# A change to a kernel

A Trainium2 kernel in raw Bass. Each change is traced through the code before it is run; then its result is given, and at the end why.

## The kernel

This version passes the check below. Parts that the changes do not touch are left out, as marked.

~~~python
from contextlib import ExitStack
import concourse.bass as bass
from concourse import mybir
P = 128
F32 = mybir.dt.float32
F32R = mybir.dt.float32r
BF16 = mybir.dt.bfloat16
I32 = mybir.dt.int32
I16 = mybir.dt.int16
ALU = mybir.AluOpType
ACT = mybir.ActivationFunctionType
AX = mybir.AxisListType
# ... lines 13 to 15 left out
def gnn_moe_kernel(nc, x, src, dst, gnn_W, gnn_b_w, gnn_a, gnn_b_a, Wg, bg, W1, b1, W2, b2, out):
    N, D = x.shape
    E = src.shape[0]
    KT = D // P
    NT = -(-N // P)
    LAST = N - (NT - 1) * P
    NTN = NT * P
# ... lines 23 to 29 left out
    HD = D // 2
# ... lines 31 to 33 left out
    NX, F = W1.shape[0], W1.shape[2]
    HF = F // P
    ITEMS = 2 * NT
    TILES = (2 * N + NX * (P - 1)) // P
    ROUNDS = -(-TILES // 4)
    ROUNDS_MIN = -(-(-(-2 * N // P)) // 4)
    YR = 4
    LAG = YR + 2
    table = nc.dram_tensor("node_table", [NTN, ROW], F32).ap()
    xn_table = nc.dram_tensor("xn_table", [NTN, D], F32).ap()
    result = nc.dram_tensor("result", [NTN + P, D], F32).ap()
    with ExitStack() as ctx:
        def sb(name, shape, dt):
            return ctx.enter_context(nc.sbuf_tensor(name, shape, dt))
        def sem(name):
            return ctx.enter_context(nc.semaphore(name))
        rden = sb("rden", [P, NT], F32)
        ident = sb("ident", [P, P], F32)
        stats = sb("stats", [P, 2, 2, 6], F32)
# ... lines 53 to 65 left out
        def sg(name, shape, dt, into=None):
            top[0] += size(shape, dt)
            return (into or ctx).enter_context(nc.sbuf_tensor(name, shape, dt))
# ... lines 69 to 91 left out
        S = sg("S", [P, SR + 1, GC, P], F32, early)
        bw_b = sg("bw_b", [P, D], F32, early)
# ... lines 94 to 101 left out
        xT = sg("xT", [P, 2, 2, KT, 2 * P], F32R, early)
        Wb = sg("Wb", [P, 2, KT, D], F32R, early)
        Wf = sg("Wf", [P, KT, D], F32, early)
        junk = sg("junk", [P, 4, D], F32, early)
        edge_i = sg("edge_i", [P, 2, CJ, P], I32, early)
        edge_f = sg("edge_f", [P, 2, CJ, P], F32, early)
# ... lines 108 to 114 stand in the diff
        hot = ctx.enter_context(ExitStack())
        before_hot = top[0]
        hot_r = sg("hot_r", [P, ITEMS, P], BF16, hot)
        hot_t = sg("hot_t", [P, ITEMS, TILES], BF16, hot)
        hot_v = sg("hot_v", [P, 2, ITEMS, TILES], BF16, hot)
# ... lines 120 to 126 stand in the diff
        rounds = sg("rounds", [1, 2], I32)
        expert_of = sg("expert_of", [1, 4 * ROUNDS + 4], I32)
        src_row = sg("src_row", [P, 4 * ROUNDS + 1], I32)
        dst_row = sg("dst_row", [P, 4 * ROUNDS + 1], I32)
# ... lines 131 to 137 stand in the diff
            return sg(name, shape, dt, routing)
        Wg_sb = sr("Wg_sb", [P, KT, NX], F32)
        bg_c = sr("bg_c", [NX, 1], F32)
        count_i = sr("count_i", [P, P], I32)
        count = sr("count", [P, P], F32)
        count_b = sr("count_b", [P, P], BF16)
        part_i = sr("part_i", [P, 1], I32)
        part1 = sr("part1", [P, 1], F32)
        beyond = sr("beyond", [P, TILES], F32)
        beyond_i = sr("beyond_i", [P, TILES], I32)
        valid = sr("valid", [P, 2, NT], F32)
        below = sr("below", [P, P], F32)
        all_1 = sr("all_1", [P, P], F32)
        prob = sr("prob", [P, 2, NT], F32)
        score = sr("score", [P, NT, NX], F32)
        pr = sr("pr", [P, NT, NX], F32)
        pick = sr("pick", [P, NT, NX], F32)
        red = sr("red", [P, NT], F32)
        choice = sr("choice", [P, NX, 2, NT], F32)
        rank = sr("rank", [P, NX, ITEMS], F32)
        zeros = sr("zeros", [P, NX * ITEMS], F32)
        per = sr("per", [P, 7, NX], F32)
        per_i = sr("per_i", [P, NX], I32)
        pos = sr("pos", [P, ITEMS], F32)
        pos_i = sr("pos_i", [P, 3, ITEMS], I32)
        pos_f = sr("pos_f", [P, 2, ITEMS], F32)
        prob_b = sr("prob_b", [P, 3, ITEMS], BF16)
        prob_r = sr("prob_r", [P, 2, ITEMS], F32)
# ... lines 166 to 171 stand in the diff
        logT = sg("logT", [NX, 2, 2 * P], F32, transposed)
        transposed.close()
        top[0] = before_xnT
        hot_p = sr("hot_p", [P, 3, ITEMS, TILES], BF16)
# ... lines 176 to 192 stand in the diff
        ps_h = [[ps[4], ps[5]], [ps[6], ps[7]]]
        ps_edge = ps_h[1]
        ps_d = [ps[3], ps[2], ps[4], ps[5], ps[7]]
        assert 4 * len(ps_d) - 4 <= NT - 2 and NT <= 4 * len(ps_d)
        ps_agg = pair[0:3]
        ps_logT = [ps[6], ps[7]]
        ps_logit, ps_sum, ps_inv, ps_share = ps[4], ps[5], ps[6], ps[7]
        ps_x, ps_hT, ps_hid, ps_y = ps[0], ps[1], [ps[2], ps[3]], [ps[4], ps[5]]
        def halves(ap):
            return ap.rearrange("p (a d) -> p a d", a=2)
        def features(t):
            return acc[:, bass.ds(t, 1), :, 0:HD].rearrange("p t a d -> p (t a) d")
        ld_x = [[sem(f"ld_x{s}{j}") for j in range(2)] for s in range(2)]
        ld_W, ld_edge, ld_par = sem("ld_W"), sem("ld_edge"), sem("ld_par")
        pads, ident_ok, ids_ok, zeros_ok = sem("pads"), sem("ident_ok"), sem("ids_ok"), sem("zeros_ok")
        dv = sem("dv_setup")
        W_hi, W_ok, cst_ok, edges_f, edges_ps, edges_ok = (sem(n) for n in (
            "W_hi", "W_ok", "cst_ok", "edges_f", "edges_ps", "edges_ok"))
        mm_ps, win_ok, mm_ok = sem("mm_ps"), sem("win_ok"), sem("mm_ok")
        stats_ok, std_ok, rstd_ok, xn_ok = (sem(n) for n in ("stats_ok", "std_ok", "rstd_ok", "xn_ok"))
        xT_ps, xT_hi, xT_lo = sem("xT_ps"), sem("xT_hi"), sem("xT_lo")
        h_ps, row_ok, d_ps, d_ok = (sem(n) for n in ("h_ps", "row_ok", "d_ps", "d_ok"))
        dot_ok, s_ok, s_dst_ok = sem("dot_ok"), sem("s_ok"), sem("s_dst_ok")
        st_row = [[sem(f"st_row{s}{j}") for j in range(2)] for s in range(2)]
        idx_ok = sem("idx_ok")
        got = [sem(f"got{r}") for r in range(RING)]
        exp_ok = sem("exp_ok")
        max_ok = [sem("max_ok0"), sem("max_ok1")]
        S_ok, agg_ok = sem("S_ok"), sem("agg_ok")
        xexp_ok, xmax_ok, xS_ok, xagg_ok = (sem(n) for n in ("xexp_ok", "xmax_ok", "xS_ok", "xagg_ok"))
        acc_ok, added, xadded = sem("acc_ok"), sem("added"), sem("xadded")
        ld_x2 = [[sem(f"ld_x2_{s}{j}") for j in range(2)] for s in range(2)]
        st_xn = [[sem(f"st_xn_{s}{j}") for j in range(2)] for s in range(2)]
        ld_b = sem("ld_b")
        ld_late, ld_W1, ld_W2 = sem("ld_late"), sem("ld_W1"), sem("ld_W2")
        x1_ok, stats2_ok, aggr2_ok, std2_ok, rstd2_ok, xn2_ok = (sem(n) for n in (
            "x1_ok", "stats2_ok", "aggr2_ok", "std2_ok", "rstd2_ok", "xn2_ok"))
        xnT_ps, xnT_ok, logT_ps, logT_ok, logit_ps = (sem(n) for n in (
            "xnT_ps", "xnT_ok", "logT_ps", "logT_ok", "logit_ps"))
        shift_ok, exp2_ok, cnt_ok, cnt_ps = sem("shift_ok"), sem("exp2_ok"), sem("cnt_ok"), sem("cnt_ps")
# ... lines 233 to 245 stand in the diff
        def expert_in(eng, reg):
            return nc.s_assert_within(eng.snap(reg), 0, NX - 1,
                                      skip_runtime_bounds_check_because="the table's words are built so")
        def over_steps(eng, step):
            for u in range(4):
# ... lines 251 to 256 left out
        def over_tiles(eng, regs, step):
# ... lines 258 to 265 left out
            n_rounds = rounds_in(eng)
            with eng.Fori(2, n_rounds) as b:
                some(4 * b, 4, 4)
            if regs:
                experts(eng, regs[0:3], 4 * n_rounds)
            for k in range(2):
# ... lines 272 to 277 stand in the diff
            more = nc.s_assert_within(eng.snap(reg) & 7, 0, ROUNDS - ROUNDS_MIN,
                                      skip_runtime_bounds_check_because="so many items there are")
            return eng.snap(more + ROUNDS_MIN)
        def window_words(eng, regs, i, back=0):
            eng.load(regs, window[0:1, bass.ds(RING * i + BACK - back, len(regs))])
        def field(word, shift, mask, most):
            return nc.s_assert_within((word >> shift) & mask if shift else word & mask, 0, most,
                                      skip_runtime_bounds_check_because="the table's words are built so")
        def tile_in(word):
            return field(word, 0, 31, NT - 1)
        def extra_in(word):
            return field(word, 5, 31, NT - 1)
        def before_in(word):
            return field(word, 10, 4095, NG * NT)
        def tile_of(value):
            return nc.s_assert_within(value, 0, NT - 1, skip_runtime_bounds_check_because="a tile of the window")
        block = ctx.enter_context(nc.Block())
        @block.sync
        def _(sp):
# ... lines 297 to 344 left out
            with sp.Fori(0, NX) as e:
                sp.wait_ge(agg_ok, NG // (NX + 1) * e + 1)
                sp.dma_start(W1_e[:, bass.ds(e, 1), :, :].rearrange("p e k f -> p (e k) f"),
                             W1.rearrange("e (k p) f -> p e k f", p=P)[:, bass.ds(e, 1)]
                             .rearrange("p e k f -> p (e k) f")).then_inc(ld_W1, 16)
                sp.dma_start(W2_e[:, bass.ds(e, 1), :, :].rearrange("p e k d -> p (e k) d"),
                             W2.rearrange("e (k p) d -> p e k d", p=P)[:, bass.ds(e, 1)]
                             .rearrange("p e k d -> p (e k) d")).then_inc(ld_W2, 16)
# ... lines 353 to 358 left out
            def store_xn(u, s):
                for j in range(2):
                    sp.wait_ge(xn2_ok, 2 * u + j + 1)
                    sp.dma_start(xn_table[bass.ds((2 * u + j) * P, P), :], xn[:, s, j, :]).then_inc(st_xn[s][j], 16)
            def x_step(u, s, last=False):
                for j in range(2):
                    sp.wait_ge(x1_ok, 2 * u + j + 1)
                    load_x2(u + 2, s, j, last and j == 1)
                sp.dma_start(halves(result[bass.ds(2 * u * P, P), :]), features(2 * u)).then_inc(st_x1, 16)
# ... lines 368 to 376 left out
                    x_step(2 * i + s, s)
            x_step(NT // 2 - 4, 0)
            x_step(NT // 2 - 3, 1, last=True)
            for s in range(2):
                u = NT // 2 - 2 + s
# ... lines 382 to 394 stand in the diff
        def _(pool):
            nc.gpsimd.memset(edge_i[:, 0, :, :], 0)
            nc.gpsimd.memset(edge_i[:, 1, :, :], 4095).then_inc(pads, 1)
            nc.gpsimd.memset(ident[:, :], 0.0).then_inc(zeros_ok, 1)
            pool.wait_ge(zeros_ok, 1)
            nc.gpsimd.affine_select(out=ident[:, :], in_=ident[:, :], compare_op=ALU.not_equal, fill=1.0, base=0,
                                    pattern=[[-1, P]], channel_multiplier=1).then_inc(ident_ok, 1)
            nc.gpsimd.memset(rows[:, 0:2, :, ONE:ONE + 1], 1.0)
            nc.gpsimd.memset(rows[:, 0:2, :, ROW - 1:ROW], 0.0).then_inc(pads, 1)
            nc.gpsimd.iota(node_id[:, :], pattern=[[1, NTN]], base=0, channel_multiplier=0)
            nc.gpsimd.memset(acc[:, :, :, :], 0.0).then_inc(ids_ok, 1)
            def copy_idx(g, r):
                nc.gpsimd.tensor_copy(idx[:, r, :], srcT[:, bass.ds(GC * g, GC)]).then_inc(idx_ok, 1)
            def gather(g, r, last=False):
                pool.wait_ge(idx_ok, g + 1)
                if not (isinstance(g, int) and g < RING):
# ... lines 411 to 413 left out
                for c in range(GC):
                    nc.gpsimd.indirect_dma_start(
                        out=rows[:, r, c, :], out_offset=None, in_=table,
                        in_offset=bass.IndirectOffsetOnAxis(ap=idx[:, r, c:c + 1], axis=0)).then_inc(got[r], 16)
# ... lines 418 to 427 left out
                for r in range(RING):
                    gather(RING * i + r, r)
            for r in range(RING):
                gather(NG - RING + r, r, last=r == RING - 1)
# ... lines 432 to 437 stand in the diff
            nc.gpsimd.memset(below[:, :], 1.0)
            nc.gpsimd.memset(expert_of[:, :], 0)
            nc.gpsimd.memset(src_row[:, TILES:4 * ROUNDS + 1], 0)
            nc.gpsimd.iota(dst_row[:, TILES:4 * ROUNDS + 1], pattern=[[0, 4 * ROUNDS + 1 - TILES]], base=NTN,
                           channel_multiplier=1)
            if TILES < 4 * ROUNDS:
                nc.gpsimd.memset(share[:, TILES:4 * ROUNDS], 0.0)
            nc.gpsimd.memset(valid[:, :, :], 1.0).then_inc(consts_ok, 1)
            pool.wait_ge(consts_ok, 1)
            nc.gpsimd.affine_select(out=below[:, :], in_=below[:, :], compare_op=ALU.is_gt, fill=0.0, base=0,
                                    pattern=[[1, P]], channel_multiplier=-1)
# ... lines 449 to 482 stand in the diff
                        out=xg[:, r, :], out_offset=None, in_=xn_table,
                        in_offset=bass.IndirectOffsetOnAxis(ap=gi[:, r, :], axis=0)).then_inc(got_x[r], 16)
                    if has_add:
                        wait_to_add()
                    if not (peeled and i + 1 < YR):
                        pool.wait_ge(x_ps, i + 2 - YR)
                    copy_gi(i + 1, (r + 1) % YR)
# ... lines 490 to 503 stand in the diff
                for r in range(YR):
                    row_step(YR * b + r, r)
            for k in range(LAG):
                row_step(YR * n_rounds + k, k % YR, has_gather=False)
        @block.tensor
        def _(pe):
            regs = [pe.alloc_register(f"pe_window{k}") for k in range(RING)]
# ... lines 511 to 515 left out
            def transposes(u, s):
                for j in range(2):
                    pe.wait_ge(xn_ok, 2 * u + j + 1)
                    for k in range(KT):
# ... lines 520 to 522 left out
            def products(u, s, first):
                pe.wait_ge(xT_lo, u + 1)
                three = [(0, 0), (1, 0), (0, 1)]
# ... lines 526 to 575 left out
            def group(g, r, i):
# ... lines 577 to 580 left out
                word = pe.snap(regs[r])
# ... lines 582 to 599 left out
            def normal_T(u, s):
                for j in range(2):
                    pe.wait_ge(xn2_ok, 2 * u + j + 1)
# ... lines 603 to 621 left out
            def route_step(u, s):
                peeled = isinstance(u, int)
# ... lines 624 to 634 left out
            pe.matmul(ps_sum[:, 0:NX], below[:, :], per[:, 0, :], start=True, stop=True)
            pe.matmul(ps_sum[:, NX:2 * NX], all_1[:, :], per[:, 0, :], start=True, stop=True).then_inc(cnt_ps, 1)
            pe.wait_ge(hot_ok, 1)
            for v in range(2):
                for t in range(ITEMS):
                    m = pe.matmul(ps_inv[:, v * TILES:(v + 1) * TILES], hot_r[:, t, :], hot_v[:, v, t, :],
                                  start=(t == 0), stop=(t == ITEMS - 1))
            m.then_inc(inv_ps, 1)
            for v in range(3):
                pe.wait_ge(hot_ok, 2 + v)
                for t in range(ITEMS):
                    m = pe.matmul(ps_share[:, 0:TILES], hot_r[:, t, :], hot_p[:, v, t, :],
                                  start=(t == 0 and v == 0), stop=(t == ITEMS - 1 and v == 2))
            m.then_inc(inv_ps, 1)
# ... lines 649 to 696 stand in the diff
        def _(act):
            regs = [act.alloc_register(f"act_window{k}") for k in range(RING + 1)]
            def std_of(u, s):
                act.wait_ge(stats_ok, u + 1)
                nc.scalar.activation(std[:, s, :], mv[:, s, :, 1], ACT.Sqrt, bias=eps[:, :]).then_inc(std_ok, 1)
            def high_xT(u, s):
                act.wait_ge(xT_ps, u + 1)
                if not (isinstance(u, int) and u < 2):
                    act.wait_ge(h_ps, 2 * u - 2)
                for b in range(2):
                    m = nc.scalar.activation(xT[:, s, 0, 2 * b:2 * b + 2, :].rearrange("p k n -> p (k n)"),
                                             psT[s][b][:, :], ACT.Copy)
                m.then_inc(xT_hi, 1)
            def normal(u, s):
                for j in range(2):
                    act.wait_ge(rstd_ok, 4 * u + 4)
                    if not (isinstance(u, int) and u < 2):
# ... lines 714 to 719 left out
            nc.scalar.activation(Wb[:, 0, :, :], Wf[:, :, :], ACT.Copy).then_inc(W_hi, 1)
# ... lines 721 to 734 left out
            for b in range(len(ps_d)):
                act.wait_ge(d_ps, b + 1)
                n = min(4, NT - 4 * b) * P
                nc.scalar.activation(sdst_b[:, 4 * b * P:4 * b * P + n], ps_d[b][:, 0:n], ACT.Copy).then_inc(d_ok, 1)
# ... lines 739 to 745 left out
            def extras(r):
                word = act.snap(regs[r])
# ... lines 748 to 771 left out
            def xn_of(u, s):
                act.wait_ge(rstd2_ok, 2 * u + 2)
                for j in range(2):
                    if not (isinstance(u, int) and u < 2):
                        if j == 0:
                            act.wait_ge(xnT_ps, u - 1)
                        act.wait_ge(st_xn[s][j], 16 * (u // 2) if isinstance(u, int) else u * 8 - 8 * s)
                    nc.scalar.activation(halves(xn[:, s, j, :]), features(2 * u + j), ACT.Identity,
                                         bias=shift[:, s, j:j + 1], scale=rstd[:, s, j:j + 1]).then_inc(xn2_ok, 1)
            def xnT_of(u, s):
                act.wait_ge(xnT_ps, u + 1)
                if not (isinstance(u, int) and u < 2):
                    act.wait_ge(logT_ps, u - 1)
                for j in range(2):
                    m = nc.scalar.activation(xnT[:, s, :, j, :], psT[s][j].rearrange("p (k n) -> p k n", k=KT), ACT.Copy)
                m.then_inc(xnT_ok, 1)
            def logT_of(u, s):
                act.wait_ge(logT_ps, u + 1)
                if not (isinstance(u, int) and u < 2):
# ... lines 791 to 800 stand in the diff
                    std2_of(u + 1, 1 - s)
                if not (peeled and u >= NT // 2):
                    xn_of(u, s)
                if not (peeled and (u < 1 or u > NT // 2)):
# ... lines 805 to 830 stand in the diff
            def tile_step(i, n, _, __, parts):
                s, peeled = i % 2, isinstance(n, int)
                new, mid, old = parts
                if old:
# ... lines 835 to 846 stand in the diff
                        act.wait_ge(hidT_ps, n - 2)
                    nc.scalar.activation(act_h[:, 1 - s, :], hid[:, 1 - s, :], ACT.Gelu_apprx_tanh).then_inc(gelu_ok, 1)
                if not (peeled and n < 3):
                    share_of(n - 3, (i - 3) % YR)
            nc.scalar.activation(spare[:, 2:3], eps[:, :], ACT.Gelu_apprx_tanh)
            act.wait_ge(routed, 1)
# ... lines 853 to 859 stand in the diff
        def _(dve):
            regs = [dve.alloc_register(f"dve_window{k}") for k in range(RING + BACK)]
            n_dv = [0]
            def link(ins):
                n_dv[0] += 1
                ins.then_inc(dv, 1)
                dve.wait_ge(dv, n_dv[0])
# ... lines 867 to 870 left out
            def normal(u, s):
                for j in range(2):
                    dve.wait_ge(ld_x[s][j], 16 * (u // 2 + 1) if isinstance(u, int) else u * 8 + 16 - 8 * s)
# ... lines 874 to 879 left out
            def rstd_of(u, s):
# ... lines 881 to 885 left out
                nc.vector.scalar_tensor_tensor(out=shift[:, s, :], in0=mv[:, s, :, 0], scalar=-1.0, in1=rstd[:, s, :],
                                               op0=ALU.mult, op1=ALU.mult).then_inc(rstd_ok, 1)
# ... lines 888 to 895 left out
            def node_rows(u, s, i):
                for j in range(2):
# ... lines 898 to 900 left out
                    nc.vector.tensor_tensor(halves(rows[:, s, j, 0:2 * HALF])[:, :, 0:HD], halves(ps_h[s][j]),
                                            halves(bw_b[:, :]), ALU.add).then_inc(row_ok, 1)
# ... lines 903 to 914 left out
                nc.vector.tensor_copy(s_dst[:, bass.ds(2 * u, 2)], s_dot[:, s, 1, :]).then_inc(s_dst_ok, 1)
# ... lines 916 to 920 left out
            nc.vector.tensor_tensor(Wb[:, 1, :, :], Wf[:, :, :], Wb[:, 0, :, :].bitcast(F32), ALU.subtract).then_inc(W_ok, 1)
# ... lines 922 to 924 left out
            nc.vector.tensor_scalar(cst2[:, 1:2], ba_b[:, :], SLOPE, None, ALU.mult).then_inc(cst_ok, 1)
# ... lines 926 to 966 left out
            nc.vector.scalar_tensor_tensor(out=window[:, :], in0=win_w[:, 1, :], scalar=1024.0, in1=win_w[:, 0, :],
                                           op0=ALU.mult, op1=ALU.add).then_inc(win_ok, 2)
# ... lines 969 to 977 left out
            def add(q, tile, count):
                a = acc[:, bass.ds(tile, 1), :, :].rearrange("p t a d -> p (t a) d")
                nc.vector.tensor_tensor(a, a, ps_agg[q][:, :, 0:HALF], ALU.add).then_inc(count, 1)
# ... lines 981 to 1008 left out
            def step_of_group(g, r, i, first=False, words=None):
                words_at = r + BACK
                word = lambda back: dve.snap(regs[words_at - back])
# ... lines 1012 to 1054 left out
            def x1_of(u, s):
                for j in range(2):
                    a = features(2 * u + j)
                    dve.wait_ge(ld_x2[s][j], 16 * (u // 2 + 1) if isinstance(u, int) else u * 8 + 16 - 8 * s)
                    nc.vector.scalar_tensor_tensor(out=a, in0=a, scalar=rden[:, bass.ds(2 * u + j, 1)],
                                                   in1=halves(x_in[:, s, j, :]), op0=ALU.mult, op1=ALU.add).then_inc(x1_ok, 1)
                dve.wait_ge(x1_ok, 2 * u + 2)
# ... lines 1062 to 1073 left out
            def normal2(u, s):
                dve.wait_ge(std2_ok, u + 1)
                if not (isinstance(u, int) and u < 2):
                    dve.wait_ge(xn2_ok, 2 * u - 2)
                nc.vector.reciprocal(rstd[:, s, :], std[:, s, :]).then_inc(rstd2_ok, 1)
                dve.wait_ge(rstd2_ok, 2 * u + 1)
                nc.vector.scalar_tensor_tensor(out=shift[:, s, :], in0=mv[:, s, :, 0], scalar=-1.0, in1=rstd[:, s, :],
                                               op0=ALU.mult, op1=ALU.mult).then_inc(rstd2_ok, 1)
# ... lines 1082 to 1104 left out
            V.tensor_tensor(score[:, :, :], logit, bc_t(red[:, :]), ALU.subtract).then_inc(shift_ok, 1)
# ... lines 1106 to 1125 left out
            V.tensor_reduce(per[:, 0, :], by_item, AX.X, ALU.add).then_inc(cnt_ok, 1)
# ... lines 1127 to 1131 left out
            link(V.tensor_single_scalar(per_i[:, :], ps_sum[:, NX:2 * NX], float(P - 1), ALU.add))
            link(V.tensor_single_scalar(per_i[:, :], per_i[:, :], P.bit_length() - 1, ALU.arith_shift_right))
            link(V.tensor_copy(per[:, 2, :], per_i[:, :]))
            link(V.tensor_tensor_scan(per[:, 3, :], per[:, 2, :], zeros[:, 0:NX], 0.0, ALU.add, ALU.add))
            link(V.tensor_tensor(per[:, 5, :], per[:, 3, :], per[:, 2, :], ALU.subtract))
            link(V.scalar_tensor_tensor(out=per[:, 4, :], in0=per[:, 5, :], scalar=float(P), in1=ps_sum[:, 0:NX],
                                        op0=ALU.mult, op1=ALU.add))
            link(V.scalar_tensor_tensor(out=per[:, 6, :], in0=per[:, 4, :], scalar=-1.0, in1=per[:, 1, :],
                                        op0=ALU.add, op1=ALU.subtract))
            link(V.tensor_tensor(rank[:, :, :], rank[:, :, :], per[:, 6, :].unsqueeze(2).to_broadcast([P, NX, ITEMS]),
                                 ALU.add))
            link(V.tensor_tensor(rank[:, :, :], rank[:, :, :], by_item, ALU.mult))
            link(V.tensor_reduce(pos[:, :], rank[:, :, :].rearrange("p e i -> p i e"), AX.X, ALU.add))
            vflat = valid[:, :, :].rearrange("p c t -> p (c t)")
            link(V.scalar_tensor_tensor(out=pos[:, :], in0=vflat, scalar=float(TILES * P), in1=pos[:, :],
                                        op0=ALU.mult, op1=ALU.add))
            link(V.tensor_single_scalar(pos_i[:, 0, :], pos[:, :], -float(TILES * P), ALU.add))
# ... lines 1149 to 1155 stand in the diff
            dve.wait_ge(xnT_ps, NT // 2)
            tile_id = count_b[:, 0:TILES].unsqueeze(1).to_broadcast([P, ITEMS, TILES])
            V.tensor_tensor(hot_r[:, :, :], pos_f[:, 1, :].unsqueeze(2).to_broadcast([P, ITEMS, P]),
                            count_b[:, :].unsqueeze(1).to_broadcast([P, ITEMS, P]), ALU.is_equal)
            link(V.tensor_tensor(hot_t[:, :, :], pos_f[:, 0, :].unsqueeze(2).to_broadcast([P, ITEMS, TILES]),
                                 tile_id, ALU.is_equal))
            V.tensor_scalar(hot_v[:, 0, :, :], hot_t[:, :, :], part1[:, :], None, ALU.mult)
            V.tensor_tensor(hot_v[:, 1, :, :], hot_t[:, :, :],
                            count[:, 1:ITEMS + 1].unsqueeze(2).to_broadcast([P, ITEMS, TILES]), ALU.mult)\
# ... lines 1165 to 1167 left out
            link(V.tensor_tensor(prob_r[:, 0, :], prob_f, prob_b[:, 0, :], ALU.subtract))
            link(V.tensor_copy(prob_b[:, 1, :], prob_r[:, 0, :]))
            link(V.tensor_tensor(prob_r[:, 1, :], prob_r[:, 0, :], prob_b[:, 1, :], ALU.subtract))
# ... lines 1171 to 1176 left out
            link(V.tensor_tensor(ends[:, :, :], per[0:1, 3, :].unsqueeze(1).to_broadcast([1, TILES, NX]),
                                 count[0:1, 0:TILES].unsqueeze(2).to_broadcast([1, TILES, NX]), ALU.is_le))
            link(V.tensor_reduce(end_n[:, :], ends[:, :, :], AX.X, ALU.add))
            link(V.tensor_single_scalar(rounds[:, 1:2], per[0:1, 3, NX - 1:NX], 3.0 - 4 * ROUNDS_MIN, ALU.add))
            V.tensor_single_scalar(rounds[:, 0:1], rounds[:, 1:2], 2, ALU.arith_shift_right)
            V.tensor_single_scalar(expert_of[:, 2:TILES + 2], end_n[:, :], float(NX - 1), ALU.min)
            dve.wait_ge(inv_ps, 1)
            link(V.tensor_copy(inv[:, 0:2, :].rearrange("p v t -> p (v t)"), ps_inv[:, 0:2 * TILES]))
            link(V.scalar_tensor_tensor(out=inv[:, 2, :], in0=inv[:, 1, :], scalar=float(P), in1=inv[:, 0, :],
                                        op0=ALU.mult, op1=ALU.add))
            link(V.tensor_single_scalar(inv[:, 2, :], inv[:, 2, :], -float(P + 1), ALU.add))
            link(V.tensor_single_scalar(inv[:, 0, :], inv[:, 2, :], float(NTN), ALU.is_ge))
            link(V.scalar_tensor_tensor(out=inv[:, 0, :], in0=inv[:, 0, :], scalar=-float(NTN), in1=inv[:, 2, :],
                                        op0=ALU.mult, op1=ALU.add))
            link(V.tensor_single_scalar(inv[:, 0, :], inv[:, 0, :], 0.0, ALU.max))
            V.tensor_copy(src_row[:, 0:TILES], inv[:, 0, :])
            link(V.tensor_single_scalar(inv[:, 1, :], inv[:, 2, :], 0.0, ALU.is_lt))
            link(V.tensor_tensor(inv[:, 1, :], inv[:, 1, :], beyond[:, :], ALU.mult))
            link(V.tensor_tensor(dst_row[:, 0:TILES], inv[:, 0, :], inv[:, 1, :], ALU.add))
# ... lines 1196 to 1214 stand in the diff
                        dve.wait_ge(gelu_ok, n - 2)
                    dve.wait_ge(hid_ps, n)
                    nc.vector.tensor_tensor(hid[:, 1 - s, :], ps_hid[1 - s][:, 0:F],
                                            b1_b[:, bass.ds(e, 1), :].rearrange("p e f -> p (e f)"), ALU.add)\
                        .then_inc(hid_ok, 1)
                if old:
                    e = expert_in(dve, e_old)
                    if not (peeled and n < 4):
                        dve.wait_ge(y_ok, n - 3)
                    dve.wait_ge(y_ps, n - 1)
                    nc.vector.tensor_tensor(y_b[:, s, :], ps_y[s][:, :],
                                            b2_b[:, bass.ds(e, 1), :].rearrange("p e d -> p (e d)"), ALU.add)\
                        .then_inc(yb_ok, 1)
# ... lines 1228 to 1249 left out
~~~

## The check

Each version is built for the chip and then run in the instruction-level simulator with its race detector on. The run must end, and the outputs must be finite and agree with the reference within bounds. A version can fail by a data race, a semaphore race, a deadlock, NaN or inf, wrong values, a read of memory that it has not written, or a refusal by the build. The simulator fills memory that was never written with NaN and refuses most reads of bytes that still belong to an earlier tile.

## Change 1, to the kernel above

~~~diff
--- before.py
+++ after.py
@@ -108,7 +108,6 @@
         region3 = region2 + max(top[0] - region2, NX * (KT * F + HF * D) * 4)
         early.close()
         top[0] = 0
-        W1_hi = sg("W1_hi", [P, NX, KT, F], F32R)
         xg = sg("xg", [P, YR, D], F32)
         gi = sg("gi", [P, YR, 1], I32)
         si = sg("si", [P, YR, 1], I32)
@@ -120,7 +119,7 @@
         assert top[0] <= region1
         hot.close()
         top[0] = before_hot
-        xgT = sg("xgT", [P, 2, 2, KT * P], F32R)
+        xgT = sg("xgT", [P, 2, KT * P], F32)
         hid = sg("hid", [P, 2, F], F32)
         act_h = sg("act_h", [P, 2, F], F32)
         reach("gap1", region1)
@@ -131,7 +130,7 @@
         share = sg("share", [P, 4 * ROUNDS], F32)
         b1_b = sg("b1_b", [P, NX, F], F32)
         b2_b = sg("b2_b", [P, NX, D], F32)
-        W2_hi = sg("W2_hi", [P, NX, HF, D], F32R)
+        need = sg("need", [1, 4 * ROUNDS], I32)
         routing = ctx.enter_context(ExitStack())
         before_routing = top[0]
         def sr(name, shape, dt):
@@ -166,6 +165,12 @@
         inv = sr("inv", [P, 3, TILES], F32)
         ends = sr("ends", [1, TILES, NX], F32)
         end_n = sr("end_n", [1, TILES], F32)
+        begun = sr("begun", [1, 4 * ROUNDS, NX], F32)
+        first = sr("first", [1, 4 * ROUNDS], F32)
+        turn = sr("turn", [1, YR], I32)
+        adds_i = sr("adds_i", [1, 4 * ROUNDS, YR], I32)
+        adds_f = sr("adds_f", [1, 4 * ROUNDS, YR], F32)
+        place_i = sr("place_i", [1, YR], I32)
         transposed = ctx.enter_context(ExitStack())
         before_xnT = top[0]
         xnT = sg("xnT", [P, 2, KT, 2, P], F32, transposed)
@@ -176,17 +181,13 @@
         assert top[0] <= region2
         routing.close()
         top[0] = before_routing
-        hidT = sg("hidT", [P, 2, 2, HF * P], F32R)
+        hidT = sg("hidT", [P, 2, HF * P], F32)
         y_b = sg("y_b", [P, 2, D], F32)
         y = sg("y", [P, YR, D], F32)
         reach("gap2", region2)
-        whole = ctx.enter_context(ExitStack())
-        W1_e = sg("W1_e", [P, NX, KT, F], F32, whole)
-        W2_e = sg("W2_e", [P, NX, HF, D], F32, whole)
+        W1_e = sg("W1_e", [P, NX, KT, F], F32)
+        W2_e = sg("W2_e", [P, NX, HF, D], F32)
         assert top[0] <= region3
-        whole.close()
-        W1_lo = sg("W1_lo", [P, NX, KT, F], F32R)
-        W2_lo = sg("W2_lo", [P, NX, HF, D], F32R)
         pair = [ctx.enter_context(nc.psum_tensor(f"ps{i}", [P, 2, 512], F32)) for i in range(4)]
         ps = [pair[i // 2][:, i % 2, :] for i in range(8)]
         psT = [[ps[2 * s], ps[2 * s + 1]] for s in range(2)]
@@ -233,13 +234,12 @@
         hot_ok, inv_ps, routed = sem("hot_ok"), sem("inv_ps"), sem("routed")
         consts_ok, share_ok = sem("consts_ok"), sem("share_ok")
         st_x1 = sem("st_x1")
-        W1_hi_ok, W2_hi_ok, W1_lo_ok, W2_lo_ok = (sem(n) for n in ("W1_hi_ok", "W2_hi_ok", "W1_lo_ok", "W2_lo_ok"))
         gi_ok, si_ok = sem("gi_ok"), sem("si_ok")
         got_x = [sem(f"got_x{r}") for r in range(YR)]
-        put_y = sem("put_y")
-        x_ps, x_hi, x_lo, hid_ps, hid_ok, gelu_ok, hidT_ps, hidT_hi, hidT_lo, y_ps, yb_ok, y_ok = (sem(n) for n in (
-            "x_ps", "x_hi", "x_lo", "hid_ps", "hid_ok", "gelu_ok", "hidT_ps", "hidT_hi", "hidT_lo", "y_ps", "yb_ok",
-            "y_ok"))
+        put_y = [sem(f"put_y{r}") for r in range(YR)]
+        need_ok, add_free = sem("need_ok"), sem("add_free")
+        x_ps, x_ok, hid_ps, hid_ok, gelu_ok, hidT_ps, hidT_ok, y_ps, yb_ok, y_ok = (sem(n) for n in (
+            "x_ps", "x_ok", "hid_ps", "hid_ok", "gelu_ok", "hidT_ps", "hidT_ok", "y_ps", "yb_ok", "y_ok"))
         st_out = sem("st_out")
         def experts(eng, regs, i):
             eng.load(regs, expert_of[0:1, bass.ds(i, len(regs))])
@@ -272,6 +272,8 @@
                 step(k, 4 * n_rounds + k, regs[k + 1] if regs else None, regs[k] if regs else None,
                      (False, k == 0, True))
             return n_rounds
+        def slot_count(m, r):
+            return 16 * (m // YR) + 16 if isinstance(m, int) else 4 * (m - r % YR) + 16
         def rounds_in(eng):
             reg = eng.alloc_register("rounds")
             eng.load([reg], rounds[0:1, 0:1])
@@ -382,13 +384,14 @@
                 store_xn(u, s)
             for t in [2 * u + 1 for u in range(NT // 2 - 2)] + list(range(NT - 4, NT)):
                 sp.dma_start(halves(result[t * P:(t + 1) * P, :]), features(t)).then_inc(st_x1, 16)
-            sp.dma_start(result[NTN:NTN + P, :].rearrange("p (a d) -> p a d", a=2), features(NT - 1)).then_inc(st_x1, 16)
             sp.dma_start(b1_b[:, :, :].rearrange("p e f -> p (e f)"),
                          b1.rearrange("e f -> (e f)").partition_broadcast(P)).then_inc(ld_b, 16)
             sp.dma_start(b2_b[:, :, :].rearrange("p e d -> p (e d)"),
                          b2.rearrange("e d -> (e d)").partition_broadcast(P)).then_inc(ld_b, 16)
             sp.wait_ge(routed, 1)
-            sp.wait_ge(put_y, 16 * 4 * rounds_in(sp))
+            n_rounds = rounds_in(sp)
+            for r in range(YR):
+                sp.wait_ge(put_y[r], 16 * n_rounds + 16)
             sp.dma_start(out[0:N // 2, :], result[0:N // 2, :]).then_inc(st_out, 16)
             sp.wait_ge(st_out, 32)
         @block.gpsimd
@@ -432,6 +435,9 @@
             pool.wait_ge(acc_ok, 1)
             nc.gpsimd.iota(count_i[:, :], pattern=[[1, P]], base=0, channel_multiplier=0)
             nc.gpsimd.iota(part_i[:, :], pattern=[[0, 1]], base=1, channel_multiplier=1)
+            nc.gpsimd.iota(turn[:, :], pattern=[[-1, YR]], base=YR - 1, channel_multiplier=0)
+            for r in range(YR):
+                nc.gpsimd.memset(place_i[:, r:r + 1], 16 ** r)
             nc.gpsimd.iota(beyond_i[:, :], pattern=[[0, TILES]], base=NTN, channel_multiplier=1)
             nc.gpsimd.memset(all_1[:, :], 1.0)
             nc.gpsimd.memset(zeros[:, :], 0.0)
@@ -449,34 +455,38 @@
             nc.gpsimd.affine_select(out=valid[:, :, :], in_=valid[:, :, :], compare_op=ALU.is_ge, fill=0.0,
                                     base=N - 1, pattern=[[0, 2], [-P, NT]], channel_multiplier=-1)\
                 .then_inc(consts_ok, 1)
-            for e in range(NX):
-                pool.wait_ge(W2_hi_ok, e + 1)
-                nc.gpsimd.tensor_tensor(W2_lo[:, e, :, :], W2_e[:, e, :, :], W2_hi[:, e, :, :].bitcast(F32),
-                                        ALU.subtract).then_inc(W2_lo_ok, 1)
-            for e in range(NX):
-                pool.wait_ge(W1_hi_ok, e + 1)
-                nc.gpsimd.tensor_tensor(W1_lo[:, e, :, :], W1_e[:, e, :, :], W1_hi[:, e, :, :].bitcast(F32),
-                                        ALU.subtract).then_inc(W1_lo_ok, 1)
             def copy_gi(i, r):
                 nc.gpsimd.tensor_copy(gi[:, r, :], src_row[:, bass.ds(i, 1)]).then_inc(gi_ok, 1)
             def copy_si(i, r):
                 nc.gpsimd.tensor_copy(si[:, r, :], dst_row[:, bass.ds(i, 1)]).then_inc(si_ok, 1)
+            words = [pool.alloc_register(f"pool_need{k}") for k in range(YR)]
+            def needs(i):
+                pool.load(words, need[0:1, bass.ds(i, YR)])
+            def adds_needed(k):
+                word = pool.snap(words[k])
+                return [pool.snap((place & 240) + 16) for place in (word << 4, word, word >> 4, word >> 8)]
             def row_step(i, r, has_gather=True):
                 peeled = isinstance(i, int)
                 has_add = not (peeled and i < LAG)
                 def wait_to_add():
+                    counts = adds_needed((r - LAG) % YR)
                     pool.wait_ge(y_ok, i - LAG + 1)
-                    if not (peeled and i < LAG + 1):
-                        pool.wait_ge(put_y, 16 * (i - LAG))
+                    for k in range(YR):
+                        pool.wait_ge(put_y[k], counts[k])
+                    pool.sem_inc(add_free, 1)
                 if has_gather:
                     pool.wait_ge(gi_ok, i + 1)
                     if not (peeled and i < YR):
                         pool.wait_ge(x_ps, i + 1 - YR)
                 if has_add:
-                    pool.wait_ge(si_ok, i - LAG + 1)
+                    if (r - LAG) % YR == 0:
+                        needs(i - LAG)
                     if not has_gather:
                         wait_to_add()
+                    pool.wait_ge(si_ok, i - LAG + 1)
                 if not (peeled and i + 1 < LAG):
+                    if not (peeled and i + 1 - LAG < YR):
+                        pool.wait_ge(put_y[(r + 1 - LAG) % YR], slot_count(i + 1 - LAG, r + 1 - LAG))
                     copy_si(i + 1 - LAG, (r + 1 - LAG) % YR)
                 if has_gather:
                     nc.gpsimd.indirect_dma_start(
@@ -490,14 +500,23 @@
                 if has_add:
                     nc.gpsimd.indirect_dma_start(
                         out=result, out_offset=bass.IndirectOffsetOnAxis(ap=si[:, (r - LAG) % YR, :], axis=0),
-                        in_=y[:, (r - LAG) % YR, :], in_offset=None, compute_op=ALU.add).then_inc(put_y, 16)
+                        in_=y[:, (r - LAG) % YR, :], in_offset=None, compute_op=ALU.add)\
+                        .then_inc(put_y[(r - LAG) % YR], 16)
+            pool.wait_ge(x1_ok, NT)
+            for r in range(YR):
+                q = P // YR
+                nc.gpsimd.dma_start(result[NTN + r * q:NTN + (r + 1) * q, :].rearrange("p (a d) -> p a d", a=2),
+                                    features(NT - 1)[r * q:(r + 1) * q]).then_inc(put_y[r], 16)
             pool.wait_ge(routed, 1)
             for s in range(2):
                 for j in range(2):
                     pool.wait_ge(st_xn[s][j], 16 * NT // 4)
-            pool.wait_ge(st_x1, 16 * (NT + 1))
+            pool.wait_ge(st_x1, 16 * NT)
             copy_gi(0, 0)
-            for i in range(2 * YR):
+            for i in range(LAG):
+                row_step(i, i % YR)
+            pool.wait_ge(need_ok, 1)
+            for i in range(LAG, 2 * YR):
                 row_step(i, i % YR)
             n_rounds = rounds_in(pool)
             with pool.Fori(2, n_rounds) as b:
@@ -649,48 +668,45 @@
             def tile_step(i, n, e_mid, e_old, parts):
                 s, r, peeled = i % 2, i % YR, isinstance(n, int)
                 new, mid, old = parts
-                three = [(0, 0), (1, 0), (0, 1)]
                 if old:
                     pe.wait_ge(gelu_ok, n - 1)
                     if not (peeled and n < 3):
-                        pe.wait_ge(hidT_lo, n - 2)
+                        pe.wait_ge(hidT_ok, n - 2)
                     for k in range(HF):
                         m = pe.transpose(ps_hT[:, k * P:(k + 1) * P], act_h[:, s, k * P:(k + 1) * P], ident[:, :])
                     m.then_inc(hidT_ps, 1)
                 if new:
                     pe.wait_ge(got_x[r], tile_count(n, i))
                     if not (peeled and n < 1):
-                        pe.wait_ge(x_lo, n)
+                        pe.wait_ge(x_ok, n)
                     for k in range(KT):
                         m = pe.transpose(ps_x[:, k * P:(k + 1) * P], xg[:, r, k * P:(k + 1) * P], ident[:, :])
                     m.then_inc(x_ps, 1)
                 if mid:
                     e = expert_in(pe, e_mid)
-                    pe.wait_ge(x_lo, n)
+                    pe.wait_ge(x_ok, n)
                     if not (peeled and n < 3):
                         pe.wait_ge(hid_ok, n - 2)
                     for k in range(KT):
-                        for a, b in three:
-                            m = pe.matmul(ps_hid[1 - s][:, 0:F], xgT[:, 1 - s, a, k * P:(k + 1) * P],
-                                          (W1_hi, W1_lo)[b][:, bass.ds(e, 1), k, :].rearrange("p e f -> p (e f)"),
-                                          start=(k == 0 and (a, b) == (0, 0)), stop=(k == KT - 1 and b == 1))
+                        m = pe.matmul(ps_hid[1 - s][:, 0:F], xgT[:, 1 - s, k * P:(k + 1) * P],
+                                      W1_e[:, bass.ds(e, 1), k, :].rearrange("p e f -> p (e f)"),
+                                      start=(k == 0), stop=(k == KT - 1))
                     m.then_inc(hid_ps, 1)
                 if old:
                     e = expert_in(pe, e_old)
-                    pe.wait_ge(hidT_lo, n - 1)
+                    pe.wait_ge(hidT_ok, n - 1)
                     if not (peeled and n < 4):
                         pe.wait_ge(yb_ok, n - 3)
                     for k in range(HF):
-                        for a, b in three:
-                            m = pe.matmul(ps_y[s][:, :], hidT[:, s, a, k * P:(k + 1) * P],
-                                          (W2_hi, W2_lo)[b][:, bass.ds(e, 1), k, :].rearrange("p e d -> p (e d)"),
-                                          start=(k == 0 and (a, b) == (0, 0)), stop=(k == HF - 1 and b == 1))
+                        m = pe.matmul(ps_y[s][:, :], hidT[:, s, k * P:(k + 1) * P],
+                                      W2_e[:, bass.ds(e, 1), k, :].rearrange("p e d -> p (e d)"),
+                                      start=(k == 0), stop=(k == HF - 1))
                     m.then_inc(y_ps, 1)
             def tile_count(n, i):
                 return 16 * (n // YR + 1) if isinstance(n, int) else 4 * (n - i % YR) + 16
             pe.wait_ge(routed, 1)
-            pe.wait_ge(W1_lo_ok, NX)
-            pe.wait_ge(W2_lo_ok, NX)
+            pe.wait_ge(ld_W1, 16 * NX)
+            pe.wait_ge(ld_W2, 16 * NX)
             pe_experts = [pe.alloc_register(f"pe_expert{k}") for k in range(5)]
             over_tiles(pe, pe_experts, tile_step)
         @block.scalar
@@ -791,10 +807,6 @@
                     act.wait_ge(logit_ps, u - 1)
                 nc.scalar.activation(logT[:, s, :], ps_logT[s][0:NX, 0:2 * P], ACT.Identity, bias=bg_c[:, :])\
                     .then_inc(logT_ok, 1)
-            def high_W2(e):
-                nc.scalar.activation(W2_hi[:, bass.ds(e, 1), :, :].rearrange("p e k d -> p (e k d)"),
-                                     W2_e[:, bass.ds(e, 1), :, :].rearrange("p e k d -> p (e k d)"),
-                                     ACT.Copy).then_inc(W2_hi_ok, 1)
             def route_step(u, s):
                 peeled = isinstance(u, int)
                 if not (peeled and u >= NT // 2 - 1):
@@ -805,26 +817,15 @@
                     xnT_of(u - 1, 1 - s)
                 if not (peeled and u < 2):
                     logT_of(u - 2, s)
-                if not (peeled and not 4 <= u < NT // 2 - 2):
-                    high_W2(u - 4)
             act.wait_ge(acc_ok, 1)
             act.wait_ge(ld_late, 16 * 2)
-            act.wait_ge(ld_W1, 16 * NX)
-            act.wait_ge(ld_W2, 16 * NX)
             std2_of(0, 0)
             over_steps(act, route_step)
-            n_early = NT // 2 - 6
             act.wait_ge(shift_ok, 1)
             nc.scalar.activation(pr[:, :, :], score[:, :, :], ACT.Exp).then_inc(exp2_ok, 1)
-            for e in range(n_early, NX):
-                high_W2(e)
-            act.wait_ge(xn2_ok, NT)
-            act.wait_ge(st_x1, 16 * (NT + 1))
-            for e in range(NX):
-                nc.scalar.activation(W1_hi[:, e, :, :], W1_e[:, e, :, :], ACT.Copy).then_inc(W1_hi_ok, 1)
             def share_of(m, r):
                 if not (isinstance(m, int) and m < YR):
-                    act.wait_ge(put_y, 16 * (m + 1 - YR))
+                    act.wait_ge(put_y[r], slot_count(m, r))
                 act.wait_ge(yb_ok, m + 1)
                 nc.scalar.activation(y[:, r, :], y_b[:, r % 2, :], ACT.Copy, scale=share[:, bass.ds(m, 1)])\
                     .then_inc(y_ok, 1)
@@ -835,12 +836,12 @@
                     act.wait_ge(hidT_ps, n - 1)
                     if not (peeled and n < 4):
                         act.wait_ge(y_ps, n - 3)
-                    nc.scalar.activation(hidT[:, s, 0, :], ps_hT[:, 0:F], ACT.Copy).then_inc(hidT_hi, 1)
+                    nc.scalar.activation(hidT[:, s, :], ps_hT[:, 0:F], ACT.Copy).then_inc(hidT_ok, 1)
                 if new:
                     act.wait_ge(x_ps, n + 1)
                     if not (peeled and n < 2):
                         act.wait_ge(hid_ps, n - 1)
-                    nc.scalar.activation(xgT[:, s, 0, :], ps_x[:, :], ACT.Copy).then_inc(x_hi, 1)
+                    nc.scalar.activation(xgT[:, s, :], ps_x[:, :], ACT.Copy).then_inc(x_ok, 1)
                 if mid:
                     act.wait_ge(hid_ok, n)
                     if not (peeled and n < 3):
@@ -853,7 +854,8 @@
             act.wait_ge(share_ok, 1)
             n_rounds = over_tiles(act, None, tile_step)
             share_of(4 * n_rounds - 1, YR - 1)
-            act.wait_ge(put_y, 16 * 4 * n_rounds)
+            for r in range(YR):
+                act.wait_ge(put_y[r], 16 * n_rounds + 16)
             act.dma_start(out[N // 2:N, :], result[N // 2:N, :]).then_inc(st_out, 16)
             act.wait_ge(st_out, 32)
         @block.vector
@@ -1149,7 +1151,9 @@
             link(V.tensor_single_scalar(pos_i[:, 1, :], pos_i[:, 0, :], P.bit_length() - 1, ALU.arith_shift_right))
             link(V.tensor_single_scalar(pos_i[:, 2, :], pos_i[:, 0, :], P - 1, ALU.bitwise_and))
             link(V.tensor_copy(pos_f[:, :, :], pos_i[:, 1:3, :]))
-            dve.wait_ge(st_x1, 16 * (NT + 1))
+            dve.wait_ge(st_x1, 16 * NT)
+            for r in range(YR):
+                dve.wait_ge(put_y[r], 16)
             for s in range(2):
                 for j in range(2):
                     dve.wait_ge(st_xn[s][j], 16 * NT // 4)
@@ -1196,19 +1200,24 @@
             V.memset(spare[:, 0:1], 0.0).then_inc(routed, 1)
             hot_share(1)
             hot_share(2)
+            n_tiles = 4 * ROUNDS
+            starts = per[0:1, 5, :].unsqueeze(1).to_broadcast([1, n_tiles, NX])
+            link(V.tensor_tensor(begun[:, :, :], starts,
+                                 count[0:1, 0:n_tiles].unsqueeze(2).to_broadcast([1, n_tiles, NX]), ALU.is_le))
+            link(V.tensor_tensor(begun[:, :, :], begun[:, :, :], starts, ALU.mult))
+            link(V.tensor_reduce(first[:, :], begun[:, :, :], AX.X, ALU.max))
+            link(V.tensor_tensor(adds_i[:, :, :], first[:, :].unsqueeze(2).to_broadcast([1, n_tiles, YR]),
+                                 turn[:, :].unsqueeze(1).to_broadcast([1, n_tiles, YR]), ALU.add))
+            link(V.tensor_single_scalar(adds_i[:, :, :], adds_i[:, :, :], 2, ALU.arith_shift_right))
+            link(V.tensor_tensor(adds_f[:, :, :], adds_i[:, :, :],
+                                 place_i[:, :].unsqueeze(1).to_broadcast([1, n_tiles, YR]), ALU.mult))
+            link(V.tensor_reduce(first[:, :], adds_f[:, :, :], AX.X, ALU.add))
+            V.tensor_copy(need[:, :], first[:, :]).then_inc(need_ok, 1)
             dve.wait_ge(inv_ps, 2)
             V.tensor_copy(share[:, 0:TILES], ps_share[:, 0:TILES]).then_inc(share_ok, 1)
             def tile_step(i, n, e_mid, e_old, parts):
                 s, peeled = i % 2, isinstance(n, int)
                 new, mid, old = parts
-                if old:
-                    dve.wait_ge(hidT_hi, n - 1)
-                    nc.vector.tensor_tensor(hidT[:, s, 1, :], ps_hT[:, 0:F], hidT[:, s, 0, :].bitcast(F32),
-                                            ALU.subtract).then_inc(hidT_lo, 1)
-                if new:
-                    dve.wait_ge(x_hi, n + 1)
-                    nc.vector.tensor_tensor(xgT[:, s, 1, :], ps_x[:, :], xgT[:, s, 0, :].bitcast(F32),
-                                            ALU.subtract).then_inc(x_lo, 1)
                 if mid:
                     e = expert_in(dve, e_mid)
                     if not (peeled and n < 3):
~~~

### Trace

**Step 1. Hunks in order.**
- Layout: `W1_hi` and `W2_hi` go. `xgT` and `hidT` lose their split half and become F32. `need` is added before `routing`. `begun`, `first`, `turn`, `adds_i`, `adds_f`, `place_i` go inside `routing`. `W1_e`/`W2_e` stay, and the `_lo` tiles go.
- Semaphores: the hi/lo ones go. `x_ok` and `hidT_ok` replace pairs, `put_y` becomes four, and `need_ok` and `add_free` are new. `slot_count` is new.
- SP: the pad-row store leaves, and the final wait becomes four waits at `16 * n_rounds + 16`.
- Pool: `turn`/`place_i` are built, the `_lo` subtractions are dropped, `wait_to_add` is rewritten, pad rows are stored in four DMAs, and `need_ok` is waited before step LAG.
- PE: one fp32 product replaces three, and it waits for `ld_W1`/`ld_W2`.
- ACT: the high parts are dropped, and share and final waits go per slot.
- DVE: `st_x1` is waited at NT plus `put_y[r]` at 16. The need table is computed, and the low parts are dropped.

**Step 2. Bounds on shapes.** The assert on `ps_d` gives 16 <= NT - 2 and NT <= 20, so NT is 18 or 20 (steps go in pairs). TILES is at most about 40 + NX; with NX of 8 it is 47, so ROUNDS is 12 and there are 48 tile slots. NX itself is not printed.

**Step 3. Is the need word right?** `turn[r]` = 3 - r, so `adds_i` = (first + 3 - r) >> 2, the number of tiles m < first with m % 4 == r. For first = 5 that is 2,1,1,1, which is correct. `place_i` is 1, 16, 256, 4096, so the fp32 sum stays near 50000, below 2^24. Decoding: `word << 4`, `word`, `word >> 4`, `word >> 8`, each `& 240`, give digits 0 to 3 times 16. Adding 16 covers the pad store. Digits are at most 12, so no carry occurs.

**Step 4. Are the words loaded when used?** At i = 6, r = 2, (2 - 6) % 4 = 0, so `needs(0)` runs. Steps 7, 8, 9 use words 1, 2, 3; words 2 and 3 cross into the loop at b = 2 with registers intact. Step 10 loads `needs(4)`. In the tail k = 0 and 1 use words 2 and 3, and k = 2 loads 4n - 4, ending at 4n - 1 inside `need`. `need_ok` is waited before step 6. Pool partition-0 constants `turn` and `place_i` precede the `consts_ok` increment on `valid`.

**Step 5. Slot waits.** `slot_count(4)` = 32: pad store 16 plus add 0. With m = 4j + q the register form gives 16j + 16, the same thing. `copy_si(m)` and `share_of(m)` both wait for add m - 4, so `si` and `y` are not overwritten while read. Each `put_y[r]` has one DMA in flight: the pad store is finished before add 0 because `counts[k]` is at least 16, and add m + 4 follows add m's completion. No wait can be filled by a mixture of increments. `add_free` is incremented and nobody waits on it; that cannot block.

**Step 6. Deadlock?** Pool's pad stores wait only for `x1_ok` NT, and DVE then waits `put_y[r]` at 16 before `routed`. Pool steps 0 to 5 need `x_ps` up to 3, which PE, ACT and DVE reach after `share_ok` without any add. DVE's need chain comes before `share_ok` and needs nothing from those steps. `share_of(4)` needs add 0, which needs `y_ok` 1 from `share_of(0)`. The chain closes.

**Step 7. Compute buffers.** PE at n waits `x_ok` n before reusing `ps_x`. ACT writes `xgT[s]` after `hid_ps` n - 1, meaning tile n - 2 is consumed. `hidT[s]` waits `y_ps` n - 3, so tile n - 4 is consumed, and PE's transpose waits `hidT_ok` n - 2. Matmul operands are F32 on both sides and outputs stay in one bank. PE waits for the full counts of both weight loads, the only value at which the Trainium skill's DMA page says the data has landed.

**Step 8. Aliases.** `hidT`, `y_b` and `y` lie over routing tiles, including `begun` and `count`. ACT starts after `share_ok`, which DVE raises after the need copy and after `inv_ps` 2. The low region (`xg`, `hot_r`) is written after DVE has waited `st_x1` NT, `put_y[r]` 16 and `st_xn`. Region starts and the earlier tenants' ends are left out, so their sums cannot be formed; the totals shrink.

**Step 9. Which adds may now overlap?** Formerly add m waited for `16 * (i - LAG)` of one `put_y`, fully serial. Now it waits only for adds of tiles before `first[m]`, the start tile of its expert, plus add m - 4 through its slot. Inside one expert each node appears once, so real rows differ. Between experts, every earlier add is finished, pad rows included.

**Step 10. Is that true of the tiles past the end?** The loop covers 4 * n_rounds tiles, and `rounds` is (total + 3 - 4 * ROUNDS_MIN) >> 2 above the minimum, so n_rounds = ceil(total / 4). Take total = 42: tiles 42 and 43 are empty. There `inv` is zero, `inv[:, 2]` = -(P + 1), `src_row` = 0, `inv[:, 1]` = 1, and `dst_row` = `beyond` = NTN + p. Both tiles add to row NTN + p for every p. `first[42]` and `first[43]` are the greatest start not above the tile: the last expert's start, say 38, or 42 if the last expert is empty. Either way `first[43]` is at most 42.

**Step 11. Does anything else order add 43 after add 42?** For tile 43 `put_y[2]` is waited at 16 * adds + 16, with adds counting tiles 2, 6, ... below 38 or 42. Add 42 is not counted. The slot wait covers add 39. `y_ok` 44 is ACT's share, which waited `put_y[3]`. Add 42 is therefore possibly in flight when add 43 issues, on the same bytes of `result`. The last expert's partial tile 41 has pads at its high partitions, naming the same NTN + p rows as tile 42, and when first = 38 these are unordered too. Pool queue order does not help: the skill's DMA page says two DMAs through one engine are unordered, and that an accumulate beside another access of the same bytes must wait for the earlier semaphore.

**Step 12. Does it matter for values?** The empty rows have zero share and the pad rows never reach `out`, so results agree. It remains two read-modify-writes of the same DRAM bytes with nothing between them. It is absent only when total is a multiple of 4, since one trailing tile still meets the pads of tile total - 1 whenever the last nonempty expert ends partially and no later empty expert starts there.

**Step 13. Weighing.** Table arithmetic, slots, aliases and waits hold. The open place is the pad rows NTN..NTN + 127, hit by accumulating DMAs of trailing tiles that `need` does not separate. Values should be right. The forecast is a data race reported on `result`, the uncertainty being whether the item counts leave trailing tiles and how finely the detector follows indirect destinations.

Verdict before the run: it fails with a data race (chance of passing: 40 in 100).

### Result

The version failed with a data race.

~~~text
RaceCondition: Single-core race (core 0)
READ(result) without proper synchronization with prior op WRITE(result) that updates put_y2 to 192, but this READ only waited on put_y2 >= 176. Both are SDMA packets (numbered per (queue, engine) ring, over the whole run, in the order their producers registered them): prior is packet #410 on SWDGE queue 0 (qPoolDynamic) engine 4; current is packet #411 on SWDGE queue 0 (qPoolDynamic) engine 4: same ring (engine 4), but no packet from #410 up to (not including) #411 carries DMB, and a bit on the later packet itself orders nothing before it. Remedy: DMB on the earlier packet (or one between them [cut]
Prior Instruction I-1410 :  PL DMACopy out=[dt.float32@result_set:[[512, 2688], [1, 512]]] in=[dt.float32@y_set+1024:[[2048, 128], [1, 512]], dt.int32@si_set+2:[[4, 128], [1, 1]], R[Pool_last_index_1408]] queue=qPoolDynamic mode=Copy oob_is_err=True cce_op=AluOpType.add single_packet=False ant_dge_precooked=False  update:S[put_y2]+=16
Current Instruction I-1452 :  PL DMACopy out=[dt.float32@result_set:[[512, 2688], [1, 512]]] in=[dt.float32@y_set+1536:[[2048, 128], [1, 512]], dt.int32@si_set+3:[[4, 128], [1, 1]], R[Pool_last_index_1450]] queue=qPoolDynamic mode=Copy oob_is_err=True cce_op=AluOpType.add single_packet=False ant_dge_precooked=False  update:S[put_y3]+=16
~~~

## Trying a fix

Steps 10 and 11 found it. `put_y2` reaching 192 is add 42; the current add 43 on `put_y3` counted `put_y2` only to 176, add 38. A repair must make `first` equal the tile's own number from the last expert's end onward.

~~~diff
--- before.py
+++ after.py
@@ -1207,4 +1207,7 @@
             link(V.tensor_tensor(begun[:, :, :], begun[:, :, :], starts, ALU.mult))
             link(V.tensor_reduce(first[:, :], begun[:, :, :], AX.X, ALU.max))
+            link(V.scalar_tensor_tensor(out=begun[:, :, 0], in0=count[0:1, 0:n_tiles], scalar=per[0:1, 3, NX - 1:NX],
+                                        in1=count[0:1, 0:n_tiles], op0=ALU.is_ge, op1=ALU.mult))
+            link(V.tensor_tensor(first[:, :], first[:, :], begun[:, :, 0], ALU.max))
             link(V.tensor_tensor(adds_i[:, :, :], first[:, :].unsqueeze(2).to_broadcast([1, n_tiles, YR]),
                                  turn[:, :].unsqueeze(1).to_broadcast([1, n_tiles, YR]), ALU.add))
~~~

From the total in `per[0:1, 3, NX - 1:NX]` onward, `first` becomes the tile number, so add 43 waits for `put_y2` at 192 and add 42 waits for the pads of the last expert. Digits stay at most 12 with 48 slots, earlier adds are awaited only, and `begun` is free after the linked reduction. No space is added. What remains is a fault in the final stores that this race hid, or a refusal of the strided scratch view; both look unlikely. Chance of passing: 87 in 100.

The patched version passed the check.

The run confirms that no reported race remains once trailing tiles wait; it was not run on a chip. The patch cures the fault for every count of trailing tiles, giving up the overlap of their adds with earlier ones, even with full tiles that name no pad row. Adds inside one expert still overlap. That add 42 belongs to a trailing tile, and that there are 48 slots, the forecast guessed: neither is shown. Nor must a repair set `first`, as the try says: any wait that orders these adds behind the earlier adds on the pad rows would do.

## Why change 1 failed

The rule, from the DMA page of the Trainium skill: an accumulating DMA must wait for the semaphore of an earlier access to the same bytes. Queue order does not replace that wait.

The passing kernel's `pool.wait_ge(put_y, 16 * (i - LAG))` serialised all adds, pad rows included.

On a chip the accesses are just as unordered, but on the pad rows these adds carry share zero, and `out` copies only rows below N. By the code, the result would survive (not run).

The trace in hindsight. The forecast was right. Steps 10 and 11 decided it, down to the pair of adds 42 and 43. The "only" of step 9 is too strong: before add m, Pool has also waited for add m - 3, in front of `copy_si` of tile m + 1. For add 43 that is add 40, so the pair stays open.

Step 12 is false in "absent only when total is a multiple of 4": with one trailing tile it is also absent if the last nonempty expert ends on a full tile, or if a later empty expert starts there.

The result settles the doubt whether the item counts leave an unordered pair. The patched version passed while adds of one expert may still overlap, which suggests that the detector follows actual rows. The message does not by itself exclude the example start 38: its `need` wait is 160 (9 adds), but the slot wait before `copy_si` of tile 42 brings Pool to 176 in any case. NX and N come from the shapes of the inputs, which are not printed, and the earlier memory regions stayed on left-out lines.

To carry over. When a single serial wait on accumulating scatters is replaced by waits derived from which real rows can collide, check the padding rows and trailing empty tiles too: they may share destinations that the derivation leaves out.
